# Twelve-layer transformer decoder with attention and routed expert layers

A Trainium2 kernel in Tile, and a series of changes to it. Each change is traced through the code, then its result is given.

The kernel keeps eight sequences of 256 tokens in `xs` and runs twelve attention, cross-attention and expert layers over them, each ending in a normalisation written back to `xs` and, except in the last, a transposed copy in `xT`. TensorE fills PSUM banks, VectorE and ScalarE empty them, and weights stream through the six-slot `ring` pool. For the last layer, `route_pair` scatters each token to its two experts' rows of the DRAM buffer `slots`, and `route_tiles` turns the counts per expert into 23 tiles of 256 rows. For each tile, `l3_ffn` gathers rows and weights, runs a two-layer perceptron and stores the answer in `given`, from which `gather` and `combine` collect each token's two shares. Semaphores and slot waits come from the framework's tracking of each tile's readers and writers.

## The inputs

The reference program's inputs, by name, type and shape:

~~~text
x: float32 [8, 256, 256]
ctx_768: float32 [8, 256, 192]
mask_BxS2_bk0: bool [8, 256]
L0_attn_wq: float32 [16, 256, 16]
L0_attn_bq: float32 [16, 1, 16]
L0_attn_wk: float32 [16, 256, 16]
L0_attn_bk: float32 [16, 1, 16]
L0_attn_wv: float32 [16, 256, 16]
L0_attn_bv: float32 [16, 1, 16]
L0_attn_wo: float32 [256, 256]
L0_attn_bo: float32 [256]
L0_xattn_Wq: float32 [256, 256]
L0_xattn_bq: float32 [256]
L0_xattn_Wk: float32 [192, 256]
L0_xattn_bk: float32 [256]
L0_xattn_Wv: float32 [192, 256]
L0_xattn_bv: float32 [256]
L0_ffn_gate_w: float32 [256, 8]
L0_ffn_Wg: float32 [8, 256, 512]
L0_ffn_Wu: float32 [8, 256, 512]
L0_ffn_Wd: float32 [8, 512, 256]
L1_attn_Wq: float32 [256, 256]
L1_attn_bq: float32 [256]
L1_attn_Wk: float32 [256, 256]
L1_attn_bk: float32 [256]
L1_attn_Wv: float32 [256, 256]
L1_attn_bv: float32 [256]
L1_attn_Wo: float32 [256, 256]
L1_attn_bo: float32 [256]
L1_xattn_ln_x_g: float32 [192]
L1_xattn_ln_x_b: float32 [192]
L1_xattn_ln_l_g: float32 [256]
L1_xattn_ln_l_b: float32 [256]
L1_xattn_qn_g: float32 [64]
L1_xattn_kn_g: float32 [64]
L1_xattn_Wq: float32 [256, 256]
L1_xattn_Wkv: float32 [512, 192]
L1_xattn_Wlkv: float32 [512, 256]
L1_xattn_Wo: float32 [256, 256]
L1_xattn_bo: float32 [256]
L1_ffn_Wr: float32 [256, 8]
L1_ffn_W1: float32 [8, 256, 1024]
L1_ffn_b1: float32 [8, 1024]
L1_ffn_W2: float32 [8, 1024, 256]
L1_ffn_b2: float32 [8, 256]
L2_attn_w_qkv: float32 [256, 768]
L2_attn_w_out: float32 [256, 256]
L2_xattn_Wq: float32 [256, 512]
L2_xattn_Wk: float32 [192, 512]
L2_xattn_Wv: float32 [192, 512]
L2_xattn_Wo: float32 [512, 256]
L2_xattn_bo: float32 [256]
L2_ffn_Ws1: float32 [256, 128]
L2_ffn_Ws2: float32 [128, 256]
L2_ffn_W1: float32 [8, 256, 128]
L2_ffn_W2: float32 [8, 128, 256]
L2_ffn_Wr: float32 [256, 8]
L3_attn_Wq: float32 [256, 1024]
L3_attn_Wk: float32 [256, 1024]
L3_attn_Wv: float32 [256, 1024]
L3_attn_Wo: float32 [1024, 256]
L3_attn_rel_emb: float32 [32, 16]
L3_xattn_Wq: float32 [256, 1024]
L3_xattn_Wk: float32 [192, 1024]
L3_xattn_Wv: float32 [192, 1024]
L3_xattn_Wo: float32 [1024, 256]
L3_xattn_bo: float32 [256]
L3_ffn_shared_w1: float32 [1024, 256]
L3_ffn_shared_w2: float32 [256, 1024]
L3_ffn_experts_w1: float32 [8, 1024, 256]
L3_ffn_experts_w2: float32 [8, 256, 1024]
L3_ffn_gate_w: float32 [8, 256]
~~~

## The kernel

This version passes the check below. Parts that the changes do not touch are left out, as marked.

~~~python
from contextlib import ExitStack, contextmanager
import numpy as np
import concourse.bass as bass
import concourse.tile as tile
from concourse.ap import dram_disjoint_views
from concourse import mybir
from concourse.masks import make_identity
from concourse._compat import with_exitstack
F32 = mybir.dt.float32
I32 = mybir.dt.int32
U8 = mybir.dt.uint8
AF = mybir.ActivationFunctionType
ALU = mybir.AluOpType
AX = mybir.AxisListType
PSUM = bass.MemoryType.PSUM
P = 128
B, S, D, C = 8, 256, 256, 192
NT = S // P
NB2 = B // 2
CK = C // 2
E8 = 8
NTILES = 2 * B * S // 256 + E8 - 1
NEG = -1.0e30
LN_EPS = 1e-5
@with_exitstack
def decoder_kernel(ctx: ExitStack, tc: tile.TileContext, t: dict, out: bass.AP, run=range(12)):
    nc = tc.nc
    const = ctx.enter_context(tc.tile_pool(name="const", bufs=1))
    xpool = ctx.enter_context(tc.tile_pool(name="xpool", bufs=1))
    xtpool = ctx.enter_context(tc.tile_pool(name="xtpool", bufs=6))
    ring = ctx.enter_context(tc.tile_pool(name="ring", bufs=6))
    small = ctx.enter_context(tc.tile_pool(name="small", bufs=4))
    rows = ctx.enter_context(tc.tile_pool(name="rows", bufs=4))
    dram = ctx.enter_context(tc.tile_pool(name="dram", bufs=1, space=bass.MemoryType.DRAM))
    ps = ctx.enter_context(tc.tile_pool(name="ps", bufs=2, space=PSUM))
    by_layer = [None, {}]
    @contextmanager
    def banks(**alias):
        with tc.tile_pool(name="psl", bufs=2, space=PSUM, reuse_waits="tile") as pool:
            by_layer[:] = [pool, alias]
            yield
    def bank(tag, name):
        tag = by_layer[1].get(tag, tag)
        pool = ps if tag in ("mm", "av") else by_layer[0]
        return pool.tile([P, 512], F32, tag=tag, name=name)
    def two_banks(name):
        return by_layer[0].tile([P, 2, 512], F32, tag="st", name=name)
    ident = const.tile([P, P], F32, tag="ident", name="ident")
    make_identity(nc, ident)
    nhalf = const.tile([P, 24], F32, tag="nhalf", name="nhalf")
    nc.gpsimd.memset(nhalf, -0.5)
    iota8 = const.tile([P, 4, E8], F32, tag="iota8", name="iota8")
    nc.gpsimd.iota(iota8, pattern=[[0, 4], [1, E8]], base=0, channel_multiplier=0,
                   allow_small_or_imprecise_dtypes=True)
    sums5 = const.tile([P, 2, B], F32, tag="sums5", name="sums5")
    iotap = const.tile([P, 1], F32, tag="iotap", name="iotap")
# ... lines 57 to 59 left out
    TT = B * NT
    slots = dram.tile([E8 * B * S, D], F32, tag="slots", name="slots")
    given = dram.tile([NTILES * 256, D], F32, tag="given", name="given")
    cmask = const.tile([P, P], F32, tag="cmask", name="cmask")
# ... lines 64 to 66 left out
    hc = const.tile([P, 6], F32, tag="hc", name="hc")
    nc.sync.dma_start(out=hc, in_=t["strips"])
    def load_cols(name, n):
        a = const.tile([P, n], F32, tag=name, name=f"c_{name}")
        nc.sync.dma_start(out=a, in_=t[name])
        return a
    def load_row(name, n):
        a = rows.tile([P, D + 8], F32, tag="row", name=f"c_{name}")[:, :n]
        nc.sync.dma_start(out=a, in_=t[name].partition_broadcast(P))
        return a
    xs = []
    for b in range(B):
        xb = xpool.tile([P, NT, D], F32, tag=f"x{b}", name=f"x{b}")
# ... lines 80 to 83 left out
    def wtile(name):
        return ring.tile([P, 2048], F32, tag="w", name=name)
    def wload(dst, src):
        nc.sync.dma_start(out=dst, in_=src)
    def wpart(w, c0, k, cols, src):
        p = src.shape[0] // k
        v = w[:p, c0:c0 + k * cols].rearrange("p (k c) -> p k c", k=k)
        wload(v, src.rearrange("(k p) c -> p k c", p=p))
        return v
    turn = [0]
    chains = {}
    def in_order(ins):
        ins = ins.ins
        if ins.engine in chains:
            if chains[ins.engine] is not None:
                tc.add_manual_dep(ins, chains[ins.engine].name,
# ... lines 100 to 104 left out
    def order_of_text(*engines):
        chains.update({e: None for e in engines})
        yield
        chains.clear()
    class InOrder:
        def __getattr__(self, op):
            return lambda *args, **kw: in_order(getattr(nc.vector, op)(*args, **kw))
    dve = InOrder()
    def matmul(*args, **kw):
        in_order(nc.tensor.matmul(*args, **kw))
    def transpose(*args):
        in_order(nc.tensor.transpose(*args))
    def evac(dst, src):
        turn[0] += 1
        if turn[0] % 3 == 0:
            nc.scalar.copy(dst, src)
        else:
            dve.tensor_copy(dst, src)
    def leave(dst, src):
        if mybir.EngineType.DVE in chains:
            nc.scalar.copy(dst, src)
        else:
            evac(dst, src)
    def rstd_of(srcs, name):
        n = len(srcs)
        st = small.tile([P, n, 6], F32, tag="st", name=f"st_{name}")
        mv = small.tile([P, n, 2], F32, tag="mv", name=f"mv_{name}")
# ... lines 132 to 134 left out
        ve = small.tile([P, n], F32, tag="ve", name=f"ve_{name}")
        nc.gpsimd.tensor_scalar(ve, mv[:, :, 1], LN_EPS, None, ALU.add)
        rs = small.tile([P, n], F32, tag="rs", name=f"rs_{name}")
        nc.gpsimd.tensor_tensor(rs, ve, nhalf[:, :n], ALU.pow)
        return mv, rs
    def transpose_x(b, name):
        p, off = b // 2, (b % 2) * S
        if b % 2 == 0:
            xT_next[p] = xtpool.tile([P, 2, 2 * S], F32, tag="xT", name=f"xT{p}_{name}")
# ... lines 144 to 155 left out
    def norm_stats(b, y, name):
        return (b, y) + rstd_of([y[:, q, :] for q in range(NT)], f"{name}_{b}")
    def norm_scaled(of):
        b, y, mv, rs = of
        for q in range(NT):
            dve.tensor_scalar(xs[b][:, q, :], y[:, q, :], mv[:, q, 0:1], rs[:, q:q + 1],
                                    ALU.subtract, ALU.mult)
    def norm(b, y, name):
        norm_scaled(norm_stats(b, y, name))
    def finish(b, name, last):
        if last:
            nc.sync.dma_start(out=out[b].rearrange("(t p) d -> p t d", p=P), in_=xs[b])
        else:
            transpose_x(b, name)
    def norm_and_transpose(b, y, name, last):
        norm(b, y, name)
        finish(b, name, last)
    def xTb(b):
        return [xT[b // 2][:, c, (b % 2) * S:(b % 2) * S + S] for c in range(2)]
# ... lines 175 to 190 left out
    def exp_scores(wk, sc, segs, sums, s0, name):
        n = segs[-1][2]
        nm = small.tile([P, 2], F32, tag="nm", name=f"nm_{name}")
# ... lines 194 to 199 left out
        ex = wk.tile([P, 512], F32, tag="ex", name=f"ex_{name}", bufs=3)
# ... lines 201 to 204 left out
    def keys_first(wk, ex, n, name):
# ... lines 206 to 208 left out
        eT = wk.tile([P, 512], F32, tag="eT", name=f"eT_{name}", bufs=3)
        evac(eT[:, :n], tr[:, :n])
        return eT
    def softmax_av(wk, sc, segs, v, vcol, d, av, acol, sums, s0, name):
        n = segs[-1][2]
        ex = exp_scores(wk, sc, segs, sums, s0, name)
# ... lines 215 to 221 left out
    def normalized(wk, av, sums, nh, d, name):
        rc = small.tile([P, NT, nh], F32, tag="rc", name=f"rc_{name}")
        dve.reciprocal(rc, sums)
        at = wk.tile([P, NT, 256], F32, tag="at", name=f"at_{name}", bufs=2)
# ... lines 226 to 230 left out
    def transposed(wk, at, name, aT_bufs=6):
# ... lines 232 to 236 left out
        aT = wk.tile([P, 2, S], F32, tag="aT", name=f"aT_{name}", bufs=aT_bufs)
# ... lines 238 to 247 left out
    def add_x(wk, b, po, bo, name):
        if bo is not None:
            xb = wk.tile([P, NT, D], F32, tag="xb", name=f"xb_{name}", bufs=2)
# ... lines 251 to 253 left out
        y = wk.tile([P, NT, D], F32, tag="y", name=f"y_{name}", bufs=2)
        dve.tensor_tensor(y, po.rearrange("p (q d) -> p q d", q=NT), xb, ALU.add)
        return y
    def project_out(wk, b, aTs, wo, bo, name):
        return add_x(wk, b, project_out_mm(aTs, wo, name), bo, name)
    ALL_KEYS = [(0, 0, S), (1, S, 2 * S)]
    def attention16(li, kind, wq, wk_, wv, wo, tabs=None, kbias=None, bv=None, bo=None, last=False):
        H, d = 16, 16
        AUG = (17, 1)
        causal = kind == "causal"
        UNITS = [(0, 0), (0, 1), (1, 0), (1, 1)]
        with tc.tile_pool(name=f"wk{li}", bufs=2) as wk:
            vpads, nms = [], []
            for i in range(2):
                vp = wk.tile([P, NT, H, 32], F32, tag=f"vp{i}", name=f"vp{li}_{i}", bufs=1)
                nc.gpsimd.memset(vp, 0.0)
                vpads.append(vp)
                nm = wk.tile([P, NT, P], F32, tag=f"nm{i}", name=f"nm{li}_{i}", bufs=1)
                nc.gpsimd.memset(nm, 0.0)
                nms.append(nm)
            ones = wk.tile([P, 2, 32], F32, tag="ones", name=f"ones{li}", bufs=1)
# ... lines 275 to 292 left out
            def project_qk(b, k):
                pt = proj_T(wk_ if k else wq, xTb(b), 0, f"p{'qk'[k]}_{li}_{b}")
                return pt.rearrange("p (c s) -> p c s", c=2)
            def leave_qk(b, k, pt):
                for i in (2 * k, 2 * k + 1):
                    tg = wk.tile([P, 2, S], F32, tag=f"qk{i}", name=f"qk{i}_{li}_{b}")
                    masked(tg, pt, i)
                    qk[b, i] = tg
# ... lines 301 to 312 left out
            def project_v(b):
                leave_v(b, proj_tok(wv, xTb(b), 0, f"pv_{li}_{b}"))
            def step(i, s, first=lambda: None):
# ... lines 316 to 356 left out
                if i >= 0:
                    n = 3 * P if causal else 2 * S
                    eT = wk.tile([P, 2, 512], F32, tag="eT", name=f"eT_{li}_{b2}_{c2}{e2}{u2}", bufs=6)
# ... lines 360 to 373 left out
            def less_max(i, e, tr):
                b, c = blocks[i]
                qm = wk.tile([P, S], F32, tag=f"qm{e}", name=f"qm{e}_{li}_{b}_{c}")
# ... lines 377 to 395 left out
            def normalise(i, half):
# ... lines 397 to 399 left out
                if (c, half) == (0, 0):
                    aTs[b] = wk.tile([P, 2, S], F32, tag="aT", name=f"aT_{li}_{b}")
                av = avs[i]
                lo, hi = half * P, (half + 1) * P
                rc = wk.tile([P, P], F32, tag="rc", name=f"rc_{li}_{b}_{c}{half}", bufs=4)
# ... lines 405 to 462 left out
    def unit_exp(wk, st, nseg, name):
        n = 1024 // nseg
        flat = st.rearrange("p i k -> p (i k)").rearrange("p (g k) -> p g k", g=nseg)
        nm = small.tile([P, 4], F32, tag="nm", name=f"nm_{name}")
        dve.tensor_reduce(nm[:, :nseg], flat, AX.X, ALU.max, negate=True)
        ex = wk.tile([P, 1024], F32, tag="ex", name=f"ex_{name}", bufs=3)
        ex = ex.rearrange("p (g k) -> p g k", g=nseg)
        sums = small.tile([P, 4], F32, tag="us", name=f"us_{name}")
# ... lines 471 to 474 left out
    def unit_scale(of):
        ex, sums, nseg, name = of
        rc = small.tile([P, 4], F32, tag="urc", name=f"urc_{name}")
# ... lines 478 to 480 left out
        return ex
    def unit_weights(wk, st, nseg, name):
        return unit_scale(unit_exp(wk, st, nseg, name))
    def unit_transposed(wk, blocks, name, eT=None):
# ... lines 485 to 487 left out
        if eT is None:
            eT = wk.tile([P, 1024], F32, tag="eT", name=f"eT_{name}", bufs=3)
        leave(eT, tr.rearrange("p i k -> p (i k)"))
        return eT
    def attention64(li, H, wq, wk_, wv, wo, scale, kv_of, bo=None, rel=None, last=False, behind=None):
        d = 64
        NG = H // 4
        with tc.tile_pool(name=f"wk{li}", bufs=3) as wk:
            bias = rel
            def project(b, g):
# ... lines 498 to 500 left out
                qg = wk.tile([P, 2, S], F32, tag="qg", name=f"qg_{gn}")
# ... lines 502 to 504 left out
                kg = wk.tile([P, 2, S], F32, tag="kg", name=f"kg_{gn}")
                nc.vector.tensor_copy(kg, pk.rearrange("p (c s) -> p c s", c=2))
                pv = proj_tok(wv, kv, g * 256, f"pv_{gn}")
                vg = wk.tile([P, NT, 256], F32, tag="vg", name=f"vg_{gn}")
                evac(vg, pv.rearrange("p (q d) -> p q d", q=NT))
                return qg, kg, vg
            units = [(b, g, c) for b in range(B) for g in range(NG) for c in range(2)]
            groups, exs, eTs, avs, aTs = {}, {}, {}, {}, {}
            def scores(n):
                b, g, c = units[n]
                un = f"{li}_{b}_{g}_{c}"
                if c == 1 and n + 1 < len(units):
                    groups[units[n + 1][:2]] = project(*units[n + 1][:2])
                qg, kg, _ = groups[b, g]
                st = two_banks(f"s_{un}")
                for q in range(NT):
                    for i in range(2):
                        r = 64 * i
                        nc.tensor.matmul(st[:, i, q * S:(q + 1) * S],
                                         qg[r:r + d, c, q * P:(q + 1) * P], kg[r:r + d, c, :],
                                         start=True, stop=True)
                if bias is not None:
                    h = 4 * g + 2 * c
                    for q in range(NT):
                        part = st[:, :, q * S:(q + 1) * S]
                        nc.vector.tensor_tensor(part, part,
                                                bias[:, h:h + 2, P * (1 - q):P * (1 - q) + S],
                                                ALU.add)
                exs[n] = unit_weights(wk, st, 4, un)
            def turn_over(n):
                ex = exs.pop(n)
                eTs[n] = unit_transposed(wk, [ex[:, 2 * i + q, k * P:(k + 1) * P] for i in range(2)
                                              for k in range(2) for q in range(NT)],
                                         "_".join(map(str, (li,) + units[n])))
            def attend(n):
                b, g, c = units[n]
                vg = groups[b, g][2]
                if c == 0:
                    avs[b, g] = bank("av", f"av_{li}_{b}_{g}")
                av, eT = avs[b, g], eTs.pop(n)
                for k in range(2):
                    for i in range(2):
                        nc.tensor.matmul(av[64 * i:64 * i + d, c * S:(c + 1) * S],
                                         vg[:, k, (2 * c + i) * d:(2 * c + i + 1) * d],
                                         eT[:, (2 * i + k) * S:(2 * i + k + 1) * S],
                                         start=(k == 0), stop=(k == 1), skip_group_check=True)
                if c == 1:
                    aT = wk.tile([P, 2, S], F32, tag="aT", name=f"aT_{li}_{b}_{g}", bufs=5)
                    evac(aT, av.rearrange("p (c s) -> p c s", c=2))
                    aTs.setdefault(b, []).append(aT)
                    if g == NG - 1:
                        y = project_out(wk, b, aTs.pop(b), wo, bo, f"{li}_{b}")
                        norm_and_transpose(b, y, f"l{li}", last)
                        if behind is not None:
                            behind(b)
            groups[units[0][:2]] = project(*units[0][:2])
            for n in range(len(units) + 3):
# ... lines 562 to 567 left out
    def bc8(a, n):
        return a.unsqueeze(2).to_broadcast([P, n, E8])
    def top2(L, n, name):
        vals, hots, ids = [], [], []
        cur = L
        for i in range(2):
            v = small.tile([P, n], F32, tag=f"tv{i}", name=f"tv{i}_{name}")
            dve.tensor_reduce(v, cur, AX.X, ALU.max)
            eq = small.tile([P, n, E8], F32, tag=f"teq{i}", name=f"teq{i}_{name}")
            dve.tensor_tensor(eq, cur, bc8(v, n), ALU.is_equal)
            cand = small.tile([P, n, E8], F32, tag=f"tcd{i}", name=f"tcd{i}_{name}")
            dve.scalar_tensor_tensor(cand, eq, -8.0, iota8[:, :n, :], ALU.mult, ALU.add)
            ix = small.tile([P, n], F32, tag=f"tix{i}", name=f"tix{i}_{name}")
            dve.tensor_reduce(ix, cand, AX.X, ALU.min)
            hot = small.tile([P, n, E8], F32, tag=f"tht{i}", name=f"tht{i}_{name}")
# ... lines 583 to 586 left out
            if i == 0:
                cur = small.tile([P, n, E8], F32, tag="tcur", name=f"tcur_{name}")
                dve.scalar_tensor_tensor(cur, hot, -3.0e38, L, ALU.mult, ALU.add)
        return vals, hots, ids
    def softmax2(vals, n, name):
        df = small.tile([P, n], F32, tag="s2d", name=f"s2d_{name}")
        dve.tensor_tensor(df, vals[1], vals[0], ALU.subtract)
        ee = small.tile([P, n], F32, tag="s2e", name=f"s2e_{name}")
        nc.scalar.activation(ee, df, AF.Exp)
        sm = small.tile([P, n], F32, tag="s2s", name=f"s2s_{name}")
        dve.tensor_scalar(sm, ee, 1.0, None, ALU.add)
        p1 = small.tile([P, n], F32, tag="s2p", name=f"s2p_{name}")
        dve.reciprocal(p1, sm)
        p2 = small.tile([P, n], F32, tag="s2q", name=f"s2q_{name}")
        dve.tensor_tensor(p2, ee, p1, ALU.mult)
        return p1, p2
    def token_logits(xTp, wr, name):
# ... lines 604 to 608 left out
        L = small.tile([P, 2 * NT, E8], F32, tag="L", name=f"L_{name}")
        nc.vector.tensor_copy(L, pl[:, :2 * NT * E8].rearrange("p (i e) -> p i e", e=E8))
        return L
    def top2_gates(p, wr, gates, name, trunc):
        n = 2 * NT
        L = token_logits(xT[p], wr, name)
        vals, hots, _ = top2(L, n, name)
        probs = softmax2(vals, n, name)
        if trunc:
            cut = []
            for i, pr in enumerate(probs):
                c = small.tile([P, n], F32, tag=f"cut{i}", name=f"cut{i}_{name}")
# ... lines 621 to 623 left out
        g2 = small.tile([P, n, E8], F32, tag="g2", name=f"g2_{name}")
# ... lines 625 to 627 left out
    def load_router(name):
        wr = const.tile([P, 2, E8], F32, tag=name, name=f"c_{name}")
        nc.sync.dma_start(out=wr, in_=t[name].rearrange("(c p) e -> p c e", p=P))
        return wr
# ... lines 632 to 654 left out
    def weights16(name, ws):
        w = wtile(name)
        return [wpart(w, 512 * i, 2, 256, src) for i, src in enumerate(ws)]
    def add_biases16(w, table, name):
        tabs = w.rearrange("p (a c s) -> p a c s", a=4, c=2)
        wload(tabs, t[table])
        for i, n in enumerate(("bq", "bk")):
            col = load_cols(f"{name}_{n}", 2)
            for e in range(2):
                part = small.tile([P, 2], F32, tag="bm", name=f"bm_{name}_{n}{e}")
# ... lines 665 to 670 left out
    def l0_attn(last):
        wq, wk_, wv, wo = weights16("w0a", [t[f"L0_attn_{n}"] for n in ("wq", "wk", "wv", "wo")])
        kbias = const.tile([P, 4, 2], F32, tag="kb0", name="kb0")
# ... lines 674 to 684 left out
    def clear_slots():
        routed["clear"] = True
        zero = wtile("zero")
        nc.gpsimd.memset(zero, 0.0)
        n = E8 * B * S // 16
        for i in range(16):
            nc.sync.dma_start(out=slots[i * n:(i + 1) * n].rearrange("(p r) d -> p (r d)", p=P), in_=zero)
    def l0_xattn(last):
        w = wtile("w0x")
        wq = wpart(w, 0, 2, 256, t["L0_xattn_Wq"])
        wk_ = wpart(w, 512, 2, 256, t["L0_xattn_Wk"])
        wv = wpart(w, 1024, 2, 256, t["L0_xattn_Wv"])
        bq, bk = load_cols("L0_xattn_bq", 2), load_cols("L0_xattn_bk", 2)
        bqs = const.tile([P, 2], F32, tag="bqs1", name="bqs1")
        nc.gpsimd.tensor_scalar(bqs, bq, 1.0 / 16.0, None, ALU.mult)
        bv = load_row("L0_xattn_bv", D)
        clear_slots()
        with tc.tile_pool(name="wk1", bufs=3) as wk:
            for b in range(B):
                nm = f"1_{b}"
                kv = ctxTb(b)
                pq = proj_T(wq, xTb(b), 0, f"pq_{nm}")
                qg = wk.tile([P, 2, S], F32, tag="qg", name=f"qg_{nm}")
                for c in range(2):
                    nc.scalar.activation(qg[:, c, :], pq[:, c * S:(c + 1) * S], AF.Identity,
                                         bias=bqs[:, c:c + 1], scale=1.0 / 16.0)
                pk = proj_T(wk_, kv, 0, f"pk_{nm}")
                kg = wk.tile([P, 2, S], F32, tag="kg", name=f"kg_{nm}")
                for c in range(2):
                    nc.vector.tensor_scalar(kg[:, c, :], pk[:, c * S:(c + 1) * S], bk[:, c:c + 1],
                                            None, ALU.add)
                pv = proj_tok(wv, kv, 0, f"pv_{nm}")
                vg = wk.tile([P, NT, D], F32, tag="vg", name=f"vg_{nm}")
                nc.vector.tensor_tensor(vg, pv.rearrange("p (q d) -> p q d", q=NT),
                                        bv.unsqueeze(1).to_broadcast([P, NT, D]), ALU.add)
                sc = bank("sc", f"sc_{nm}")
                for q in range(NT):
                    for c in range(2):
                        nc.tensor.matmul(sc[:, q * S:(q + 1) * S], qg[:, c, q * P:(q + 1) * P],
                                         kg[:, c, :], start=(c == 0), stop=(c == 1))
                av = bank("av", f"av_{nm}")
                sums = small.tile([P, NT, 1], F32, tag="sums", name=f"sums_{nm}")
                softmax_av(wk, sc, ALL_KEYS, vg, 0, D, av, 0, sums, 0, nm)
                rc = small.tile([P, NT, 1], F32, tag="rc", name=f"rc_{nm}")
                nc.vector.reciprocal(rc, sums)
                y = wk.tile([P, NT, D], F32, tag="y", name=f"y_{nm}", bufs=2)
                for q in range(NT):
                    nc.vector.scalar_tensor_tensor(y[:, q, :], av[:, q * D:(q + 1) * D], rc[:, q, :],
                                                   xs[b][:, q, :], ALU.mult, ALU.add)
                norm_and_transpose(b, y, "l1", last)
    def l0_ffn(last):
        NF = 4
        wr = load_router("L0_ffn_gate_w")
        with tc.tile_pool(name="wk2", bufs=2) as wk:
            gates = []
            for p in range(NB2):
                g = wk.tile([P, 2 * NT, E8], F32, tag=f"gate{p}", name=f"g2_{p}", bufs=1)
                L = token_logits(xT[p], wr, f"2_{p}")
                n = 2 * NT
                mx = small.tile([P, n], F32, tag="amx", name=f"amx_{p}")
                nc.vector.tensor_reduce(mx, L, AX.X, ALU.max)
                nc.vector.tensor_tensor(L, L, bc8(mx, n), ALU.subtract)
                ex = small.tile([P, n, E8], F32, tag="aex", name=f"aex_{p}")
                nc.scalar.activation(ex, L, AF.Exp)
                sm = small.tile([P, n], F32, tag="asm", name=f"asm_{p}")
                nc.vector.tensor_reduce(sm, ex, AX.X, ALU.add)
                rc = small.tile([P, n], F32, tag="arc", name=f"arc_{p}")
# ... lines 752 to 754 left out
            for e in range(E8):
# ... lines 756 to 759 left out
                for p in range(NB2):
                    h = wk.tile([P, NF, 512], F32, tag="h", name=f"h2_{e}_{p}")
                    for f in range(NF):
                        pg = hidden(p, wg, f, "mm", f"pg_{e}_{p}_{f}")
                        pu = hidden(p, wu, f, "sc", f"pu_{e}_{p}_{f}")
                        sg = wk.tile([P, 512], F32, tag="sg", name=f"sg_{e}_{p}_{f}", bufs=3)
# ... lines 766 to 776 left out
    def l1_xattn(last):
# ... lines 778 to 784 left out
        gq = const.tile([P, 1], F32, tag="gq4", name="gq4")
# ... lines 786 to 788 left out
        with tc.tile_pool(name="wk4", bufs=2) as wk:
            m32 = wk.tile([P, B * S // 4], I32, tag="m32", name="m32", bufs=1)
# ... lines 791 to 793 left out
            def front_stats(b):
                nm = f"4_{b}"
                cb = wk.tile([P, NT, C], F32, tag="cb", name=f"cb_{nm}")
# ... lines 797 to 800 left out
            def front_norms(b):
                nm, zs = f"4_{b}", []
                for src, n, name, mv, rs in front[b].pop("stats"):
                    z = wk.tile([P, NT, n], F32, tag=f"z{n}", name=f"z_{name}", bufs=1)
# ... lines 805 to 809 left out
                mb = wk.tile([P, S], F32, tag="mb", name=f"mb_{nm}")
# ... lines 811 to 813 left out
            def front_sources(b):
                nm = f"4_{b}"
                for i, (z, w, tag) in enumerate(zip(front[b].pop("z"), (P, CK), ("lT", "cT"))):
# ... lines 817 to 821 left out
                    zT = wk.tile([w, 2, S], F32, tag=tag, name=f"{tag}_{nm}", bufs=1)
# ... lines 823 to 831 left out
            def front_project(b):
                nm, f = f"4_{b}", front[b]
                raw = wk.tile([P, 3, NT * H, d], F32, tag="raw", name=f"raw_{nm}", bufs=1)
                n = NT * H
                ss = small.tile([P, 3, n], F32, tag="ss4", name=f"ss_{nm}")
                for i, (w, s) in enumerate(((wq, f["lT"]), (wkv, f["cT"]), (wlkv, f["lT"]))):
                    pt = proj_tok(w, s, 0, f"pqk_{nm}_{i}").rearrange("p (h e) -> p h e", e=d)
                    sq = wk.tile([P, n, d], F32, tag="sq", name=f"sq_{nm}_{i}")
# ... lines 840 to 844 left out
                ms = small.tile([P, n], F32, tag="ms4", name=f"ms_{nm}")
                dve.tensor_scalar(ms, ss, 1.0 / d, 1e-16, ALU.mult, ALU.max)
                rc = small.tile([P, n], F32, tag="rc4", name=f"rc_{nm}")
# ... lines 848 to 852 left out
            def front_values(b):
                nm, f = f"4_{b}", front[b]
                vg = wk.tile([P, 2 * NT, 256], F32, tag="vg4", name=f"vg_{nm}")
# ... lines 856 to 860 left out
            def front_heads(b):
                nm, f = f"4_{b}", front[b]
                raw = f.pop("raw")
                qT = wk.tile([P, 2, S], F32, tag="qT", name=f"qT_{nm}")
# ... lines 865 to 870 left out
                kT = wk.tile([P, 2, 2 * S], F32, tag="kT", name=f"kT_{nm}")
# ... lines 872 to 891 left out
            def turn_over(n):
                b, c, q = units[n]
                ex = exs.pop(n)[0]
                if q == 0:
                    eTs[b, c] = wk.tile([P, NT, 8, P], F32, tag="eT", name=f"eT_4_{b}_{c}")
# ... lines 897 to 899 left out
            def attend(n):
# ... lines 901 to 913 left out
                if c == 1:
                    aTs[b] = wk.tile([P, 2, S], F32, tag="aT", name=f"aT_4_{b}")
# ... lines 916 to 954 left out
    def choose(b0, b1):
        n = b1 - b0
        if not chosen:
            chosen["wr"] = load_router("L1_ffn_Wr")
            chosen["row"] = const.tile([P, 2, B], I32, tag="row5", name="row5")
            chosen["prob"] = const.tile([P, 2, B], F32, tag="prob5", name="prob5")
            chosen["mean"] = const.tile([P, P], F32, tag="mean5", name="mean5")
            nc.gpsimd.memset(chosen["mean"], 1.0 / S)
        pl = bank("tr", f"pl_5_{b0}")
        for c in range(2):
            part = small.tile([P, n, E8], F32, tag="pr5", name=f"pr_5_{b0}_{c}")
# ... lines 966 to 969 left out
        L = small.tile([P, n, E8], F32, tag="L", name=f"L_5_{b0}")
        dve.tensor_copy(L, pl[:, :n * E8].rearrange("p (b e) -> p b e", e=E8))
        vals, _, ids = top2(L, n, f"5_{b0}")
        for k, p in enumerate(softmax2(vals, n, f"5_{b0}")):
            dve.tensor_copy(chosen["prob"][:, k, b0:b1], p)
            rowf = small.tile([P, n], F32, tag="rowf", name=f"rowf_5_{b0}_{k}")
            dve.tensor_scalar(rowf, ids[k], 8.0, float(P), ALU.add, ALU.mult)
            dve.tensor_tensor(chosen["row"][:, k, b0:b1], rowf, iotap.to_broadcast([P, n]), ALU.add)
    def fetch(j):
        got = []
        for n in ("w1", "w2", "b"):
            w = wtile(f"w5_{n}_{j}") if n != "b" else rows.tile([P, D + 8], F32, tag="row",
# ... lines 982 to 987 left out
    def l1_ffn(last):
        NF = 8
# ... lines 990 to 996 left out
        with tc.tile_pool(name="wk5", bufs=2) as wk, order_of_text(mybir.EngineType.PE):
            hs = {}
            def rise(j):
                w1, _, bs = chosen["w", j]
                w1, b1 = w1.rearrange("p (c f) -> p c f", c=2), bs[:, D:]
                h = hs[j] = wk.tile([P, NF, S], F32, tag="h5", name=f"h_5_{j}")
# ... lines 1003 to 1014 left out
            def fall(j):
# ... lines 1016 to 1023 left out
                ty = wk.tile([P, NT, D], F32, tag="ty", name=f"ty_5_{j}")
# ... lines 1025 to 1044 left out
    def l2_attn(last):
        wq, wk_, wv, wo = weights16("w6a", [t[f"L2_attn_{n}"] for n in ("wq", "wk", "wv", "w_out")])
        attention16(6, "causal", wq, wk_, wv, wo, last=last)
# ... lines 1048 to 1055 left out
    def l2_ffn(last):
# ... lines 1057 to 1063 left out
        with tc.tile_pool(name="wk8", bufs=3) as wk:
            gates = wk.tile([P, NB2, 2 * NT, E8], F32, tag="gate", name="g8", bufs=1)
            every = wk.tile([P, P], F32, tag="ones8", name="ones8", bufs=1)
            nc.gpsimd.memset(every, 1.0)
            def expert(p, e):
                ph = hidden(p, w1s[e], 0, "mm" if e % 2 else "sc", f"ph8_{p}_{e}")
                rl = wk.tile([P, 512], F32, tag="rl", name=f"rl8_{p}_{e}")
                nc.scalar.activation(rl, ph, AF.Relu)
                h = wk.tile([P, 1, 512], F32, tag="h8", name=f"h8_{p}_{e}")
# ... lines 1073 to 1076 left out
            most = small.tile([P, 1], F32, tag="most8", name="most8", bufs=1)
# ... lines 1078 to 1080 left out
            count = small.tile([P, 1], I32, tag="count8", name="count8", bufs=1)
# ... lines 1082 to 1091 left out
    def relative_bias():
        W = S + P
# ... lines 1094 to 1100 left out
        bias = pool9[0].tile([P, 16, W], F32, tag="bias", name="bias9")
        lines = dram.tile([16, P, 512], F32, tag="lines", name="lines9")
# ... lines 1103 to 1127 left out
    def route_setup():
        def keep(shape, name, dt=F32):
            return routed["pool"].tile(shape, dt, tag=name, name=f"{name}11")
        nonlocal before, allones, k256, e2048, tile_no, place_no
        before = keep([P, P], "before")
        nc.gpsimd.memset(before, 1.0)
        nc.gpsimd.affine_select(out=before, in_=before, compare_op=ALU.is_gt, fill=0.0, base=0,
                                pattern=[[1, P]], channel_multiplier=-1)
        allones = keep([P, P], "allones")
        nc.gpsimd.memset(allones, 1.0)
        k256 = keep([P, E8], "k256")
        nc.gpsimd.tensor_scalar(k256, iota8[:, 0, :], 256.0, None, ALU.mult)
        e2048 = keep([P, E8], "e2048")
        nc.gpsimd.tensor_scalar(e2048, iota8[:, 0, :], float(B * S), None, ALU.mult)
        tile_no = keep([P, NTILES], "tile_no")
        nc.gpsimd.iota(tile_no, pattern=[[1, NTILES]], base=0, channel_multiplier=0,
                       allow_small_or_imprecise_dtypes=True)
        place_no = keep([P, NT], "place_no")
        nc.gpsimd.iota(place_no, pattern=[[P, NT]], base=0, channel_multiplier=1,
                       allow_small_or_imprecise_dtypes=True)
        if "clear" not in routed:
            clear_slots()
        routed["keep"] = keep
        routed["wr"] = load_router("L3_ffn_gate_w")
        routed["hot"] = [keep([P, TT, E8], f"hot{k}") for k in range(2)]
        routed["share"] = [keep([P, TT], f"share{k}") for k in range(2)]
        routed["rank"] = keep([P, TT, E8], "rank")
        count = keep([P, E8], "count")
        nc.gpsimd.memset(count, 0.0)
        routed["count"] = count
        routed["views"] = dram_disjoint_views(slots, 2 * TT)
    def route_pair(p, xTp):
        r, n, nm = routed, 2 * NT, f"11_{p}"
        part = slice(n * p, n * (p + 1))
        L = token_logits(xTp, r["wr"], nm)
        vals, hots, _ = top2(L, n, nm)
        both = small.tile([P, n, E8], F32, tag="both", name=f"both_{nm}")
        nc.vector.tensor_tensor(both, hots[0], hots[1], ALU.add)
        bank_ = bank("tr", f"rank_{nm}")
        flat = both.rearrange("p i e -> p (i e)")
        w = n * E8
        nc.tensor.matmul(bank_[:, 0:w], before, flat, start=True, stop=True)
        nc.tensor.matmul(bank_[:, w:2 * w], allones, flat, start=True, stop=True)
        pre = bank_[:, 0:w].rearrange("p (i e) -> p i e", e=E8)
        tot = bank_[:, w:2 * w].rearrange("p (i e) -> p i e", e=E8)
        for i in range(n):
            nc.vector.tensor_tensor(r["rank"][:, n * p + i, :], pre[:, i, :], r["count"], ALU.add)
            nc.vector.tensor_tensor(r["count"], tot[:, i, :], r["count"], ALU.add)
        place = small.tile([P, n, E8], F32, tag="place", name=f"place_{nm}")
        nc.vector.tensor_tensor(place, r["rank"][:, part, :],
                                e2048.unsqueeze(1).to_broadcast([P, n, E8]), ALU.add)
        for k in range(2):
            at = small.tile([P, n, E8], F32, tag=f"at{k}", name=f"at{k}_{nm}")
            nc.vector.tensor_tensor(at, hots[k], place, ALU.mult)
            row = small.tile([P, n], F32, tag=f"atr{k}", name=f"atr{k}_{nm}")
            nc.vector.tensor_reduce(row, at, AX.X, ALU.add)
            rowi = small.tile([P, n], I32, tag=f"ati{k}", name=f"ati{k}_{nm}")
            nc.vector.tensor_copy(rowi, row)
            for i in range(n):
                nc.gpsimd.indirect_dma_start(
                    out=r["views"][2 * (n * p + i) + k],
                    out_offset=bass.IndirectOffsetOnAxis(ap=rowi[:, i:i + 1], axis=0),
                    in_=xs[2 * p + i // NT][:, i % NT, :], in_offset=None)
            nc.gpsimd.tensor_copy(r["hot"][k][:, part, :], hots[k])
        for k, pr in enumerate(softmax2(vals, n, nm)):
            nc.gpsimd.tensor_copy(r["share"][k][:, part], pr)
    def route_tiles():
        keep, count = routed["keep"], routed["count"]
        over = keep([P, E8, E8], "over")
        nc.vector.tensor_tensor(over, count.unsqueeze(2).to_broadcast([P, E8, E8]),
                                k256.unsqueeze(1).to_broadcast([P, E8, E8]), ALU.is_gt)
        tiles = keep([P, E8], "tiles")
        nc.vector.tensor_reduce(tiles, over, AX.X, ALU.add)
        ends = [keep([P, 8 + E8], f"ends{k}") for k in range(2)]
        for c in ends:
            nc.gpsimd.memset(c[:, 0:8], 0.0)
        nc.vector.tensor_copy(ends[0][:, 8:], tiles)
        for k in range(3):
            s_, d_ = ends[k % 2], ends[1 - k % 2]
            nc.vector.tensor_tensor(d_[:, 8:], s_[:, 8:], s_[:, 8 - 2 ** k:8 + E8 - 2 ** k], ALU.add)
        start, end = ends[1][:, 7:7 + E8], ends[1][:, 8:]
        last_ = keep([P, 1], "lastt")
        nc.vector.tensor_scalar(last_, end[:, E8 - 1:], 1.0, None, ALU.subtract)
        no = keep([P, NTILES], "no")
        nc.vector.tensor_scalar(no, tile_no, last_, None, ALU.min)
        full = [P, NTILES, E8]
        of = keep(full, "of")
        past = keep(full, "past")
        nob = no.unsqueeze(2).to_broadcast(full)
        nc.vector.tensor_tensor(of, start.unsqueeze(1).to_broadcast(full), nob, ALU.is_le)
        nc.vector.tensor_tensor(past, end.unsqueeze(1).to_broadcast(full), nob, ALU.is_le)
        nc.vector.tensor_tensor(of, of, past, ALU.subtract)
        def of_tile(values, name):
            prod = keep(full, f"{name}p")
            nc.vector.tensor_tensor(prod, of, values.unsqueeze(1).to_broadcast(full), ALU.mult)
            v = keep([P, NTILES], name)
            nc.vector.tensor_reduce(v, prod, AX.X, ALU.add)
            return v
# ... lines 1226 to 1236 left out
        both = [P, NTILES, NT]
        xrow = keep(both, "xrow")
        nc.vector.tensor_tensor(xrow, first.unsqueeze(2).to_broadcast(both),
                                place_no.unsqueeze(1).to_broadcast(both), ALU.add)
        nc.vector.tensor_tensor(xrow, xrow, most.unsqueeze(2).to_broadcast(both), ALU.min)
        xrowi = keep(both, "xrowi", I32)
        nc.vector.tensor_copy(xrowi, xrow)
        where = []
        for k in range(2):
            hot, rank = routed["hot"][k], routed["rank"]
# ... lines 1247 to 1249 left out
            nc.vector.tensor_tensor(hot, hot, rank, ALU.mult)
            at = keep([P, TT], f"back{k}")
            nc.vector.tensor_reduce(at, hot, AX.X, ALU.add)
            w = keep([P, TT], f"backi{k}", I32)
            nc.vector.tensor_copy(w, at)
            where.append(w)
        return wrowi, xrowi, where
    def l3_ffn(last):
        NF = 8
        if "pool" not in routed:
            routed["pool"] = ctx.enter_context(tc.tile_pool(name="route", bufs=1))
# ... lines 1261 to 1263 left out
        wrowi, xrowi, where = route_tiles()
        share = routed["share"]
        with tc.tile_pool(name="wk11", bufs=2) as wk:
            fetched = {}
            def fetch_weights(j):
                w = [wtile(f"w11{c}_{j}") for c in "ab"]
                for k in range(2):
                    nc.gpsimd.indirect_dma_start(
                        out=w[k], out_offset=None, in_=t[f"L3_ffn_w{k + 1}"],
                        in_offset=bass.IndirectOffsetOnAxis(ap=wrowi[:, j:j + 1], axis=0))
                fetched[j] = w
            def shared_weights(name):
                w = [wtile(f"w11{c}_{name}") for c in "ab"]
                wload(w[0].rearrange("p (c f) -> p c f", c=2),
                      t["L3_ffn_shared_w1"].rearrange("(c p) f -> p c f", p=P))
                wload(w[1].rearrange("p (f d) -> p f d", f=NF),
                      t["L3_ffn_shared_w2"].rearrange("(f p) d -> p f d", p=P))
                return w
            def perceptron(srcs, w, name):
                w1 = w[0].rearrange("p (c f) -> p c f", c=2)
                w2 = w[1].rearrange("p (f d) -> p f d", f=NF)
                h = wk.tile([P, NF, S], F32, tag="h", name=f"h11_{name}", bufs=3)
                for g in range(NF // 2):
                    ph = bank("mm" if g % 2 else "sc", f"ph11_{name}_{g}")
                    for i in range(2):
                        for c in range(2):
                            f = 2 * g + i
                            nc.tensor.matmul(ph[:, i * S:(i + 1) * S], w1[:, c, f * P:(f + 1) * P],
                                             srcs[c], start=(c == 0), stop=(c == 1))
                    nc.scalar.activation(h[:, 2 * g:2 * g + 2, :].rearrange("p a s -> p (a s)"), ph,
                                         AF.Silu)
                py = bank("av", f"py11_{name}")
                for q in range(NT):
                    for f in range(NF):
                        nc.tensor.matmul(py[:, q * D:(q + 1) * D], h[:, f, q * P:(q + 1) * P],
                                         w2[:, f, :], start=(f == 0), stop=(f == NF - 1))
                return py.rearrange("p (q d) -> p q d", q=NT)
            placed = {}
            def load_tile(j):
                xg = wk.tile([P, NT, D], F32, tag="xg", name=f"xg_{j}", bufs=3)
                for q in range(NT):
                    nc.gpsimd.indirect_dma_start(
                        out=xg[:, q, :], out_offset=None, in_=slots,
                        in_offset=bass.IndirectOffsetOnAxis(ap=xrowi[:, j, q:q + 1], axis=0))
                placed[j] = xg
            def turn_tile(j):
                xg = placed[j]
                tr = bank("tr", f"xgtr_{j}")
                for c in range(2):
                    for q in range(NT):
                        nc.tensor.transpose(tr[:, c * S + q * P:c * S + (q + 1) * P],
                                            xg[:, q, c * P:(c + 1) * P], ident)
                xgT = wk.tile([P, 2, S], F32, tag="xgT", name=f"xgT_{j}")
                nc.vector.tensor_copy(xgT, tr.rearrange("p (c s) -> p c s", c=2))
                placed[j] = [xgT[:, c, :] for c in range(2)]
            mixed, got = {}, {}
            def mix_tile(b):
                mixed[b] = wk.tile([P, NT, D], F32, tag="mix", name=f"mix_{b}", bufs=8)
                return mixed[b]
            def shared(b):
                py = perceptron(xTb(b), w, f"s{b}")
                src = mixed.get(b, xs[b])
                nc.vector.tensor_tensor(mixed.get(b) or mix_tile(b), py, src, ALU.add)
            def gather(b, k, q):
                if q == 0:
                    got[b, k] = wk.tile([P, NT, D], F32, tag=f"got{k}", name=f"got{k}_{b}", bufs=3)
                i = b * NT + q
                nc.gpsimd.indirect_dma_start(
                    out=got[b, k][:, q, :], out_offset=None, in_=given,
                    in_offset=bass.IndirectOffsetOnAxis(ap=where[k][:, i:i + 1], axis=0))
            def combine(b):
                src = mixed.get(b, xs[b])
                if b not in mixed:
                    mix_tile(b)
                for k in range(2):
                    for q in range(NT):
                        i = b * NT + q
                        nc.vector.scalar_tensor_tensor(mixed[b][:, q, :], got[b, k][:, q, :],
                                                       share[k][:, i:i + 1], src[:, q, :],
                                                       ALU.mult, ALU.add)
                    src = mixed[b]
            FIRST = 3
            w = shared_weights("s0")
            for j in range(2):
                load_tile(j)
                fetch_weights(j)
            for b in range(FIRST):
                shared(b)
            turn_tile(0)
            for j in range(NTILES):
                if j + 2 < NTILES:
                    load_tile(j + 2)
                    fetch_weights(j + 2)
                elif j + 2 == NTILES:
                    w = shared_weights("s1")
                if j + 1 < NTILES:
                    turn_tile(j + 1)
                py = perceptron(placed.pop(j), fetched.pop(j), str(j))
                yo = wk.tile([P, NT, D], F32, tag="yo", name=f"yo_{j}")
                nc.vector.tensor_copy(yo, py)
                nc.sync.dma_start(out=given[j * 256:(j + 1) * 256].rearrange("(q p) d -> p q d", p=P), in_=yo)
            todo = [(b, k, q) for b in range(B) for k in range(2) for q in range(NT)]
            for b in range(FIRST, B + 1):
                if b < B:
                    n = -(-len(todo) // max(B - 1 - b, 1))
                    for item in todo[:n]:
                        gather(*item)
                        if item[1:] == (1, NT - 1):
                            combine(item[0])
                            if item[0] < b:
                                norm_and_transpose(item[0], mixed[item[0]], "l11", last)
                    todo = todo[n:]
                    ahead = b in mixed
                    shared(b)
                    if ahead:
                        norm_and_transpose(b, mixed[b], "l11", last)
                    else:
                        pace = small.tile([P, 1], F32, tag="pace", name=f"pace_{b}")
                        nc.gpsimd.tensor_copy(pace, mixed[b][:, 0, 0:1])
    ctxT = const.tile([CK, 2, B * S], F32, tag="ctxT", name="ctxT")
    def ctxTb(b):
        return [ctxT[:, c, b * S:(b + 1) * S] for c in range(2)]
    with banks():
        for b in range(B):
            transpose_x(b, "in")
    nc.sync.dma_start(out=ctxT, in_=t["ctxT"].rearrange("(c p) n -> p c n", p=CK))
    layers = [l0_attn, l0_xattn, l0_ffn, l1_attn, l1_xattn, l1_ffn,
              l2_attn, l2_xattn, l2_ffn, l3_attn, l3_xattn, l3_ffn]
    biases = ExitStack()
    pool9, rel9 = [], []
    for i in run:
        xT[:] = xT_next
        if i == 10:
            routed["pool"] = ctx.enter_context(tc.tile_pool(name="route", bufs=1))
        if i in (7, 9) and not pool9:
            pool9.append(biases.enter_context(tc.tile_pool(name="bias", bufs=1)))
        with banks(**({"tr": "mm", "sc": "mm"} if i in (0, 3, 4, 6, 7, 9, 10) else {})):
            layers[i](i == run[-1])
        if i == 9:
            biases.close()
def _cols(v, n):
    return np.ascontiguousarray(v.reshape(n, P).T)
def _strips():
    z = np.zeros((4, 32, 6), np.float32)
    z[:, :16, 0] = z[:, 16:, 1] = 1.0
    z[:, 17, 2] = z[:, 1, 3] = 1.0
    z[:, :, 4:] = 0.25 * z[:, :, :2]
    return z.reshape(P, 6)
# ... lines 1412 to 1423 left out
def _gains(f):
# ... lines 1425 to 1427 left out
    for i, n in enumerate(("qn_g", "kn_g")):
        g[:, 8 + i] = np.tile(f[f"L1_xattn_{n}"], 2)
# ... lines 1430 to 1495 left out
def kernel(**inputs):
# ... lines 1497 to 1500 left out
    for name, a in _arrays(inputs).items():
        arrays[f"in_{name}"] = a
        aps[name] = nc.dram_tensor(f"in_{name}", a.shape, mybir.dt.from_np(a.dtype),
                                   kind="ExternalInput").ap()
    out = nc.dram_tensor("out_0", (B, S, D), F32, kind="ExternalOutput").ap()
# ... lines 1506 to 1510 left out
~~~

## The check

Each version is built for the chip and then run in the instruction-level simulator with its race detector on. The run must end, and the outputs must be finite and agree with the reference within bounds. A version can fail by a data race (a PSUM bank conflict among them), a semaphore race, a deadlock, NaN or inf, wrong values, a read of memory that it has not written, or a refusal by the build. The simulator fills memory that was never written with NaN and refuses most reads of bytes that still belong to an earlier tile. Tile gives a tile its slot at its first write; tiles of one tag take their slots in the order in which the code first writes them, while other ready work may be reordered; a deadlock over slots is found when the kernel is built.

## Change 1, to the kernel above

This one passes the check and is taken as given; some later changes start from it.

~~~diff
--- before.py
+++ after.py
@@ -1206,6 +1206,8 @@
             s_, d_ = ends[k % 2], ends[1 - k % 2]
             nc.vector.tensor_tensor(d_[:, 8:], s_[:, 8:], s_[:, 8 - 2 ** k:8 + E8 - 2 ** k], ALU.add)
         start, end = ends[1][:, 7:7 + E8], ends[1][:, 8:]
+        total = keep([P, 1], "total", I32)
+        nc.vector.tensor_copy(total, end[:, E8 - 1:])
         last_ = keep([P, 1], "lastt")
         nc.vector.tensor_scalar(last_, end[:, E8 - 1:], 1.0, None, ALU.subtract)
         no = keep([P, NTILES], "no")
~~~

## Change 2, on top of change 1

~~~diff
--- before.py
+++ after.py
@@ -20,6 +20,7 @@
 CK = C // 2
 E8 = 8
 NTILES = 2 * B * S // 256 + E8 - 1
+ALWAYS = 19
 NEG = -1.0e30
 LN_EPS = 1e-5
 @with_exitstack
@@ -1255,7 +1256,7 @@
             w = keep([P, TT], f"backi{k}", I32)
             nc.vector.tensor_copy(w, at)
             where.append(w)
-        return wrowi, xrowi, where
+        return wrowi, xrowi, where, total
     def l3_ffn(last):
         NF = 8
         if "pool" not in routed:
@@ -1263,7 +1264,7 @@
             route_setup()
             for p in range(NB2):
                 route_pair(p, xT[p])
-        wrowi, xrowi, where = route_tiles()
+        wrowi, xrowi, where, total = route_tiles()
         share = routed["share"]
         with tc.tile_pool(name="wk11", bufs=2) as wk:
             fetched = {}
@@ -1345,25 +1346,36 @@
                                                        ALU.mult, ALU.add)
                     src = mixed[b]
             FIRST = 3
+            def work_tiles(first, last_, behind=lambda: None):
+                for j in range(first, last_):
+                    if j + 2 < last_:
+                        load_tile(j + 2)
+                        fetch_weights(j + 2)
+                    elif j + 2 == last_:
+                        behind()
+                    if j + 1 < last_:
+                        turn_tile(j + 1)
+                    py = perceptron(placed.pop(j), fetched.pop(j), str(j))
+                    yo = wk.tile([P, NT, D], F32, tag="yo", name=f"yo_{j}")
+                    nc.vector.tensor_copy(yo, py)
+                    nc.sync.dma_start(out=given[j * 256:(j + 1) * 256].rearrange("(q p) d -> p q d", p=P), in_=yo)
+            def begin_tiles(first):
+                for j in range(first, first + 2):
+                    load_tile(j)
+                    fetch_weights(j)
             w = shared_weights("s0")
-            for j in range(2):
-                load_tile(j)
-                fetch_weights(j)
+            begin_tiles(0)
             for b in range(FIRST):
                 shared(b)
             turn_tile(0)
-            for j in range(NTILES):
-                if j + 2 < NTILES:
-                    load_tile(j + 2)
-                    fetch_weights(j + 2)
-                elif j + 2 == NTILES:
-                    w = shared_weights("s1")
-                if j + 1 < NTILES:
-                    turn_tile(j + 1)
-                py = perceptron(placed.pop(j), fetched.pop(j), str(j))
-                yo = wk.tile([P, NT, D], F32, tag="yo", name=f"yo_{j}")
-                nc.vector.tensor_copy(yo, py)
-                nc.sync.dma_start(out=given[j * 256:(j + 1) * 256].rearrange("(q p) d -> p q d", p=P), in_=yo)
+            used = nc.values_load(total[0:1, 0:1], min_val=0, max_val=NTILES)
+            with tc.If(used > ALWAYS):
+                begin_tiles(ALWAYS)
+                turn_tile(ALWAYS)
+                work_tiles(ALWAYS, NTILES)
+            again = []
+            work_tiles(0, ALWAYS, lambda: again.append(shared_weights("s1")))
+            w = again[0]
             todo = [(b, k, q) for b in range(B) for k in range(2) for q in range(NT)]
             for b in range(FIRST, B + 1):
                 if b < B:
~~~

The change returns `total` from `route_tiles`, puts tiles from `ALWAYS` on under a `tc.If` on that count, and runs the first `ALWAYS` tiles after it. Two things are to be checked: whether the tiles first written inside the `tc.If` find free slots of `w`, `xg` and `xgT` while tiles 0 and 1 are held, and whether every row of `given` that `gather` reads has been written.

Before the `tc.If`, `begin_tiles(0)` writes `xg` and a pair of `w` tiles for tiles 0 and 1, and `turn_tile(0)` uses up the first `xg`. The second `xg` has one reader, `turn_tile(1)`, which `work_tiles(0, ALWAYS, ...)` issues after the block. So one of three `xg` slots is held. The body writes four `xg` tiles and cycles through all three slots.

A `tc.If` is scheduled as one unit, so it starts only with all three free. The third needs the transposes of `turn_tile(1)`. They write a `tr` bank that follows the body's four `tr` banks in tag order, so they wait for the block, which waits for them. `w` (four of six held) and `xgT` (one of two held) fall short too, but `load_tile` comes first in `begin_tiles`, so `xg` is met first.

In `given`, tiles below `ALWAYS` write 19 * 256 = 4864 rows and the body the other 1024. An expert's tiles lie below its `end`, at most `total`, so skipped rows belong to no token. The block can never start.

Verdict: it deadlocks.

Result: the version deadlocked.

~~~text
DeadlockException: Deadlock detected!
Tile xg_19_22332 (needed by I-22331, BassTileConditionalBlock from kernel.py::1372) is waiting for a slot of tag 'xg' of pool 'wk11' (bufs=3); only 1 of that tag's slots is held (by xg_1_22163), but this control-flow block can't start until as many are free as its body uses.
If the tiles on a line above must be live at the same time, raise bufs= for their tag or give some of them another tag.
  line 1520, in kernel: with tile.TileContext(nc) as tc:
~~~

## Change 3, on top of change 1

~~~diff
--- before.py
+++ after.py
@@ -20,6 +20,7 @@
 CK = C // 2
 E8 = 8
 NTILES = 2 * B * S // 256 + E8 - 1
+ALWAYS = 19
 NEG = -1.0e30
 LN_EPS = 1e-5
 @with_exitstack
@@ -689,6 +690,7 @@
         n = E8 * B * S // 16
         for i in range(16):
             nc.sync.dma_start(out=slots[i * n:(i + 1) * n].rearrange("(p r) d -> p (r d)", p=P), in_=zero)
+        nc.sync.dma_start(out=given[ALWAYS * 256:].rearrange("(p r) d -> p (r d)", p=P), in_=zero)
     def l0_xattn(last):
         w = wtile("w0x")
         wq = wpart(w, 0, 2, 256, t["L0_xattn_Wq"])
@@ -1255,7 +1257,7 @@
             w = keep([P, TT], f"backi{k}", I32)
             nc.vector.tensor_copy(w, at)
             where.append(w)
-        return wrowi, xrowi, where
+        return wrowi, xrowi, where, total
     def l3_ffn(last):
         NF = 8
         if "pool" not in routed:
@@ -1263,12 +1265,12 @@
             route_setup()
             for p in range(NB2):
                 route_pair(p, xT[p])
-        wrowi, xrowi, where = route_tiles()
+        wrowi, xrowi, where, total = route_tiles()
         share = routed["share"]
         with tc.tile_pool(name="wk11", bufs=2) as wk:
             fetched = {}
-            def fetch_weights(j):
-                w = [wtile(f"w11{c}_{j}") for c in "ab"]
+            def fetch_weights(j, w=None):
+                w = w or [wtile(f"w11{c}_{j}") for c in "ab"]
                 for k in range(2):
                     nc.gpsimd.indirect_dma_start(
                         out=w[k], out_offset=None, in_=t[f"L3_ffn_w{k + 1}"],
@@ -1318,14 +1320,10 @@
                 xgT = wk.tile([P, 2, S], F32, tag="xgT", name=f"xgT_{j}")
                 nc.vector.tensor_copy(xgT, tr.rearrange("p (c s) -> p c s", c=2))
                 placed[j] = [xgT[:, c, :] for c in range(2)]
-            mixed, got = {}, {}
-            def mix_tile(b):
-                mixed[b] = wk.tile([P, NT, D], F32, tag="mix", name=f"mix_{b}", bufs=8)
-                return mixed[b]
+            got = {}
             def shared(b):
                 py = perceptron(xTb(b), w, f"s{b}")
-                src = mixed.get(b, xs[b])
-                nc.vector.tensor_tensor(mixed.get(b) or mix_tile(b), py, src, ALU.add)
+                nc.vector.tensor_tensor(xs[b], py, xs[b], ALU.add)
             def gather(b, k, q):
                 if q == 0:
                     got[b, k] = wk.tile([P, NT, D], F32, tag=f"got{k}", name=f"got{k}_{b}", bufs=3)
@@ -1334,36 +1332,44 @@
                     out=got[b, k][:, q, :], out_offset=None, in_=given,
                     in_offset=bass.IndirectOffsetOnAxis(ap=where[k][:, i:i + 1], axis=0))
             def combine(b):
-                src = mixed.get(b, xs[b])
-                if b not in mixed:
-                    mix_tile(b)
                 for k in range(2):
                     for q in range(NT):
                         i = b * NT + q
-                        nc.vector.scalar_tensor_tensor(mixed[b][:, q, :], got[b, k][:, q, :],
-                                                       share[k][:, i:i + 1], src[:, q, :],
+                        nc.vector.scalar_tensor_tensor(xs[b][:, q, :], got[b, k][:, q, :],
+                                                       share[k][:, i:i + 1], xs[b][:, q, :],
                                                        ALU.mult, ALU.add)
-                    src = mixed[b]
             FIRST = 3
-            w = shared_weights("s0")
-            for j in range(2):
-                load_tile(j)
-                fetch_weights(j)
-            for b in range(FIRST):
-                shared(b)
-            turn_tile(0)
-            for j in range(NTILES):
-                if j + 2 < NTILES:
-                    load_tile(j + 2)
-                    fetch_weights(j + 2)
-                elif j + 2 == NTILES:
-                    w = shared_weights("s1")
-                if j + 1 < NTILES:
-                    turn_tile(j + 1)
-                py = perceptron(placed.pop(j), fetched.pop(j), str(j))
+            def work_tile(j, w):
+                py = perceptron(placed.pop(j), w, str(j))
                 yo = wk.tile([P, NT, D], F32, tag="yo", name=f"yo_{j}")
                 nc.vector.tensor_copy(yo, py)
                 nc.sync.dma_start(out=given[j * 256:(j + 1) * 256].rearrange("(q p) d -> p q d", p=P), in_=yo)
+            w = shared_weights("s0")
+            for j in range(2):
+                fetch_weights(j)
+            for b in range(FIRST - 1):
+                shared(b)
+            used = nc.values_load(total[0:1, 0:1], min_val=0, max_val=NTILES)
+            with tc.If(used > ALWAYS):
+                for j in range(ALWAYS, NTILES):
+                    load_tile(j)
+                    turn_tile(j)
+                    fetch_weights(j, [wk.tile([P, 2048], F32, tag=f"wx{c}", name=f"wx{c}_{j}", bufs=1)
+                                      for c in "ab"])
+                    work_tile(j, fetched.pop(j))
+            for j in range(2):
+                load_tile(j)
+            shared(FIRST - 1)
+            turn_tile(0)
+            for j in range(ALWAYS):
+                if j + 2 < ALWAYS:
+                    load_tile(j + 2)
+                    fetch_weights(j + 2)
+                elif j + 2 == ALWAYS:
+                    w = shared_weights("s1")
+                if j + 1 < ALWAYS:
+                    turn_tile(j + 1)
+                work_tile(j, fetched.pop(j))
             todo = [(b, k, q) for b in range(B) for k in range(2) for q in range(NT)]
             for b in range(FIRST, B + 1):
                 if b < B:
@@ -1373,15 +1379,15 @@
                         if item[1:] == (1, NT - 1):
                             combine(item[0])
                             if item[0] < b:
-                                norm_and_transpose(item[0], mixed[item[0]], "l11", last)
+                                norm_and_transpose(item[0], xs[item[0]], "l11", last)
                     todo = todo[n:]
-                    ahead = b in mixed
+                    ahead = (b, 0) in got
                     shared(b)
                     if ahead:
-                        norm_and_transpose(b, mixed[b], "l11", last)
+                        norm_and_transpose(b, xs[b], "l11", last)
                     else:
                         pace = small.tile([P, 1], F32, tag="pace", name=f"pace_{b}")
-                        nc.gpsimd.tensor_copy(pace, mixed[b][:, 0, 0:1])
+                        nc.gpsimd.tensor_copy(pace, xs[b][:, 0, 0:1])
     ctxT = const.tile([CK, 2, B * S], F32, tag="ctxT", name="ctxT")
     def ctxTb(b):
         return [ctxT[:, c, b * S:(b + 1) * S] for c in range(2)]
~~~

The change runs tiles from `ALWAYS` on under a `tc.If` with weight tiles `wx`, clears their rows of `given`, and accumulates into `xs` instead of `mix` tiles. Two things are to be checked: whether every slot needed inside the `tc.If` can be freed without an instruction that follows it, and whether `(b, 0) in got` holds at `ahead` exactly when `combine(b)` has already been issued.

The body takes `xg`, `xgT`, `tr`, `wxa`, `wxb`, `h`, `yo` and the perceptron's banks. Of these, the tags of `wk11` are used ahead of it only by `shared(0)` and `shared(1)`, which take `h`; the readers of their `h` and of the banks filled earlier also stand ahead. `load_tile(0)`, `load_tile(1)` and `turn_tile(0)` now follow the block, so no `xg` or `xgT` is held. The "s0" pair and the pairs of tiles 0 and 1 hold all six `w` slots, but the body passes its own `wx` list and takes no `w`. Each `wx` is freed by a perceptron inside the body. `wx` costs 16 KiB, as much as the eight `mix` tiles did. The clear covers 1024 rows, 8 rows of 256 per partition, the 2048 columns of `zero`.

`todo` has four entries per `b`. For `b` from 3 to 6, `n` is 8, and at 7 it is 0, so each cut falls after whole sequences. `got[b, 0]` thus exists at `ahead` exactly when `combine(b)` was issued. Sequences 0 to 4 are normalised in the gather loop, 5 to 7 through `ahead`, each after both sums into `xs[b]`.

Verdict: it passes the check.

Result: the version passed the check.

## Change 4, on top of change 3

~~~diff
--- before.py
+++ after.py
@@ -690,7 +690,6 @@
         n = E8 * B * S // 16
         for i in range(16):
             nc.sync.dma_start(out=slots[i * n:(i + 1) * n].rearrange("(p r) d -> p (r d)", p=P), in_=zero)
-        nc.sync.dma_start(out=given[ALWAYS * 256:].rearrange("(p r) d -> p (r d)", p=P), in_=zero)
     def l0_xattn(last):
         w = wtile("w0x")
         wq = wpart(w, 0, 2, 256, t["L0_xattn_Wq"])
@@ -1320,7 +1319,7 @@
                 xgT = wk.tile([P, 2, S], F32, tag="xgT", name=f"xgT_{j}")
                 nc.vector.tensor_copy(xgT, tr.rearrange("p (c s) -> p c s", c=2))
                 placed[j] = [xgT[:, c, :] for c in range(2)]
-            got = {}
+            got, combined = {}, set()
             def shared(b):
                 py = perceptron(xTb(b), w, f"s{b}")
                 nc.vector.tensor_tensor(xs[b], py, xs[b], ALU.add)
@@ -1332,6 +1331,7 @@
                     out=got[b, k][:, q, :], out_offset=None, in_=given,
                     in_offset=bass.IndirectOffsetOnAxis(ap=where[k][:, i:i + 1], axis=0))
             def combine(b):
+                combined.add(b)
                 for k in range(2):
                     for q in range(NT):
                         i = b * NT + q
@@ -1381,7 +1381,7 @@
                             if item[0] < b:
                                 norm_and_transpose(item[0], xs[item[0]], "l11", last)
                     todo = todo[n:]
-                    ahead = (b, 0) in got
+                    ahead = b in combined
                     shared(b)
                     if ahead:
                         norm_and_transpose(b, xs[b], "l11", last)
~~~

The change drops the DMA that clears the rows of `given` from `ALWAYS * 256` on, and sets `ahead` from a set `combined` that `combine` fills. Two things are to be checked: whether every row of `given` that `where` names is written by a tile that runs, also when the `tc.If` is skipped, and whether each `xs[b]` is normalised once, after both `shared(b)` and `combine(b)`.

`over` compares `count` with 0, 256, up to 1792, so `tiles` is each expert's count over 256, rounded up, and `total` is the last prefix sum. `rank` runs from 0 to the count less one, because `before` sums only earlier tokens. A token of rank r therefore sits in tile `start` + r // 256, below its expert's `end` and so below `total`. `where` sums `hot` times `rank`, one expert per token; the lines left out before it must add the expert's first row, 256 times `start`, since the kernel's answers are right, so it names a row of that tile.

With `total` at most 19, every such row is below 4864, and `range(ALWAYS)` writes all of those. With more, the block runs all four later tiles and writes the other 1024. No gather meets an unwritten row.

`combine(b)` adds `b` to `combined`, and `gather` runs eight entries, two sequences, at each `b` from 3 to 6. Sequences 0 to 4 pass `item[0] < b` with `shared` already issued. 5, 6 and 7 fail it, are found in `combined` at their own `b`, and are normalised after `shared(b)`. Each `xs[b]` is normalised once, after both sums.

Verdict: it passes the check.

Result: the version passed the check.
